# A change to a kernel

A Trainium2 kernel in raw Bass. Each change is traced through the code before it is run; then its result is given, and at the end why.

## The inputs

From the reference program:

~~~python
kernel_name = 'mk_perceiver_d1_seqx_r4_7771d5'
~~~

The reference program's inputs, by name, type and shape:

~~~text
x: float32 [64, 64, 256]
ctx_768: float32 [64, 256, 192]
L0_xattn_Wq: float32 [256, 1024]
L0_xattn_Wk: float32 [192, 1024]
L0_xattn_Wv: float32 [192, 1024]
L0_xattn_Wo: float32 [1024, 256]
L0_xattn_bo: float32 [256]
L0_attn_wq: float32 [1024, 256]
L0_attn_wk: float32 [1024, 256]
L0_attn_wv: float32 [1024, 256]
L0_attn_wo: float32 [256, 1024]
L0_ffn_router_kernel_DE: float32 [256, 8]
L0_ffn_kernel_gating_EDF: float32 [8, 256, 512]
L0_ffn_kernel_up_EDF: float32 [8, 256, 512]
L0_ffn_kernel_down_EFD: float32 [8, 512, 256]
~~~

## The kernel

This version passes the check below. Parts that the changes do not touch are left out, as marked.

~~~python
from contextlib import ExitStack
import concourse.bass as bass
from concourse import mybir
ALU = mybir.AluOpType
ACT = mybir.ActivationFunctionType
AX_X = mybir.AxisListType.X
F32 = mybir.dt.float32
F32R = mybir.dt.float32r
P = 128
HEAD = 64
MIN_TILES = 5
EPS = 1e-5
MASKED = -1e30
DMA = 16
def wait(eng, sem, value):
    if isinstance(value, int) and value <= 0:
        return
    eng.wait_ge(sem, value)
def f32(ap):
    return ap.bitcast(F32)
def split_hi_act(nc, hi, src, scale=None):
    if scale is None:
        return nc.scalar.copy(hi, src)
    return nc.scalar.mul(hi, src, scale)
def round_pool(nc, hi, src, zero):
    return nc.gpsimd.tensor_tensor(hi, src, zero[:].to_broadcast(list(src.shape)), ALU.add)
def split_lo_dve(nc, lo, src, hi, scale=None):
    if scale is None:
        return nc.vector.tensor_tensor(lo, src, f32(hi), ALU.subtract)
    return nc.vector.scalar_tensor_tensor(out=lo, in0=src, scalar=scale, in1=f32(hi),
                                          op0=ALU.mult, op1=ALU.subtract)
def three_pass(pe, out, pairs, skip=False):
    for i, (lhs, rhs) in enumerate(pairs):
        mm = pe.matmul(out, lhs, rhs, start=(i == 0), stop=(i == len(pairs) - 1))
    return mm
def hi_lo(a_hi, a_lo, b_hi, b_lo):
    return [(a_hi, b_hi), (a_lo, b_hi), (a_hi, b_lo)]
def layer_kernel(nc, x, ctx_t, wq, wk, wv, wo, bo, sq, sk, sv, so, router, w_gate, w_up, w_down, out):
    NTOK, D = x.shape
# ... lines 40 to 44 left out
    E = wq.shape[1]
    PAIRS = E // P
# ... lines 47 to 50 left out
    HALF = 512
    SCALE = HEAD ** -0.5
    assert REM == HEAD and DC == 2 and PAIRS == 8 and HALF == 2 * J and E == 2 * HALF
    with ExitStack() as root:
        def sem(name):
            return root.enter_context(nc.semaphore(name))
        def sbuf(stack, name, shape, dt=F32):
            return stack.enter_context(nc.sbuf_tensor(name, shape, dt))
        def psum(stack, name, shape=(P, HALF)):
# ... lines 60 to 63 left out
        class Weights:
# ... lines 65 to 71 left out
            def split_hi(self, act, n):
                dmas, stage, hi, lo = self.jobs[n]
                act.wait_ge(self.loaded[n], DMA * len(dmas))
                split_hi_act(nc, hi, stage).then_inc(self.his, 1)
            def split_lo(self, dve, n):
                dmas, stage, hi, lo = self.jobs[n]
                dve.wait_ge(self.his, n + 1)
                split_lo_dve(nc, lo, stage, hi).then_inc(self.los, 1)
            def wait_split(self, eng, jobs):
                eng.wait_ge(self.los, jobs)
# ... lines 82 to 113 left out
            nc.gpsimd.tensor_tensor(ln["rstd"][:], ln["veps"][:], neg_half[:], ALU.pow).then_inc(ln["s_rstd"], 1)
        def ln_apply(dve, ln, g, into=None):
            dve.wait_ge(ln["s_rstd"], g + 1)
            for u in range(2):
                dst = ln["xn"][:, u, :] if into is None else into[:, 2 * g + u, :]
                nc.vector.tensor_scalar(dst, ln["rows"](g, u), ln["mv"][:, u, 0:1],
                                        ln["rstd"][:, u:u + 1], ALU.subtract, ALU.mult).then_inc(ln["s_xn"], 1)
        MAX_TILES = 2 * TILES + 1 + (EXPERTS - 2) * MIN_TILES
        SLOT_TILES = MAX_TILES + 1
        ROW = D + EXPERTS
        acc = nc.dram_tensor("acc", (NTOK + P, D), F32, kind="Internal").ap()
        xn_dram = nc.dram_tensor("xn", (NTOK + P, ROW), F32, kind="Internal").ap()
        x_mid = nc.dram_tensor("x_mid", (NTOK, D), F32, kind="Internal").ap()
        x_mid_rows = x_mid.rearrange("(t p) d -> p t d", p=P)
        s_blank = sem("pad_rows_zeroed")
        s_x = sem("x_first_loaded")
        x_dram = x.rearrange("(t p) d -> p t d", p=P)
        s_const = sem("const_ready")
        CONSTS = 4
        def make_consts(pool):
            nc.gpsimd.memset(ident[:], 0.0).then_inc(s_const, 1)
            nc.gpsimd.memset(neg_half[:], -0.5).then_inc(s_const, 1)
            nc.gpsimd.memset(zero[:], 0.0).then_inc(s_const, 1)
            pool.wait_ge(s_const, 3)
            nc.gpsimd.affine_select(out=ident[:], in_=ident[:], compare_op=ALU.not_equal, fill=1.0, base=0,
                                    pattern=[[-1, P]], channel_multiplier=1).then_inc(s_const, 1)
            pool.wait_ge(s_const, CONSTS)
        with ExitStack() as ph:
            SLOTS = 3
            x_ring = sbuf(ph, "x_ring", [P, SLOTS, 2, D])
            bo_b = sbuf(ph, "bo_b", [P, D])
            wq_hi, wq_lo = pair_of(ph, "wq", DC * E)
            wkt_hi, wkt_lo = pair_of(ph, "wkt", 2 * PAIRS * 2 * P)
            wv_hi, wv_lo = pair_of(ph, "wv", E)
            wv_rem = sbuf(ph, "wv_rem", [P, E], F32R)
            wo_hi, wo_lo = pair_of(ph, "wo", PAIRS * D)
            ctx_raw = sbuf(ph, "ctx_raw", [P, 2, 2, HALF])
            cx_hi = sbuf(ph, "cx_hi", [P, 2, HALF], F32R)
            cx_lo = sbuf(ph, "cx_lo", [P, 2, HALF], F32R)
            cr_hi = sbuf(ph, "cr_hi", [P, 2, HALF], F32R)
            cr_lo = sbuf(ph, "cr_lo", [P, 2, HALF], F32R)
            q_sb = sbuf(ph, "q_sb", [P, 2, 2, 2 * P], F32R)
            qk_hi = sbuf(ph, "qk_hi", [P, PAIRS, 2, 4, 2, HEAD], F32R)
# ... lines 157 to 163 stand in the diff
            xt_lo = sbuf(ph, "xt_lo", [P, DC, 2 * P], F32R)
            nmax = sbuf(ph, "nmax", [P, 4, 2])
            rsum = sbuf(ph, "rsum", [P, 4, 2])
            rinv = sbuf(ph, "rinv", [P, 4, 2])
            ln = ln_buffers(ph, "x", lambda g, u: x_ring[:, g % SLOTS, u, :])
            flat = lambda a: a.rearrange("p k j -> p (k j)")
            p_flat, pt_flat = flat(p_sb[:]), flat(pt_sb[:])
            wk_stage = [v_sb[:, 2 * c:2 * c + 2, HALF:E] for c in range(2)]
            wo_stage = pt_flat
            wk_twice = flat(ctx_raw[:, 1]).rearrange("p (k c h r d) -> p k c h r d", k=2, c=2, h=2, r=2)
            weights = Weights("x", plain_jobs(wq, wq_hi, wq_lo, [pt_flat[:, i * E:(i + 1) * E] for i in range(2)])
                              + [([(p_flat[:, 0:E], wv[0:P, :])], p_flat[:, 0:E], wv_hi[:], wv_lo[:]),
                                 ([(p_flat[0:REM, E:2 * E], wv[P:C, :]), (p_flat[REM:P, E:2 * E], wv[P:C, :])],
                                  p_flat[:, E:2 * E], wv_rem[:], wv_rem[:])]
                              + plain_jobs(wo, wo_hi, wo_lo, [wo_stage[:, i * E:(i + 1) * E] for i in range(2)]))
            Q_SPLIT, V_SPLIT, O_SPLIT = 2, 4, 6
            EARLY_WK, WARM = 5, 24
            ODD_PROJ, EVEN_PROJ = {0: 0, 1: 1, 2: 2, 4: 3, 6: 4}, {0: 5, 2: 6, 4: 7}
            ODD_UNIT = {(1, False): 0, (1, True): 1, (2, True): 2, (3, False): 3, (3, True): 4,
                        (4, True): 5, (5, True): 6, (6, True): 7, (7, True): 8}
            qk_ps = psum(ph, "qk_ps")
            v_ps = psum(ph, "v_ps")
            s_ps = [psum(ph, f"s_ps{i}") for i in range(2)]
            t_ps = psum(ph, "t_ps")
            o_ps = psum(ph, "o_ps")
            m_ps = psum(ph, "m_ps")
            y_ps = psum(ph, "y_ps")
            s_bo, s_next = sem("x_bo_loaded"), sem("x_second_loaded")
            s_more, s_kept = sem("x_more_loaded"), sem("x_kept")
            s_raw = [sem(f"x_ctx_loaded{i}") for i in range(2)]
            s_ctx, s_rem = sem("x_ctx_split"), sem("x_ctx_rem_split")
            s_wk, wk_dup, wk_mm, wk_hi_done, wk_done = sem("x_wk_loaded"), sem("x_wk_doubled"), sem("x_wk_mm"), sem("x_wk_hi"), sem("x_wk_split")
            qk_mm, qk_hi_done, qk_done = sem("x_qk_mm"), sem("x_qk_hi"), sem("x_qk_split")
            v_mm, v_done = sem("x_v_mm"), sem("x_v_copied")
            q_mm, q_hi_done, q_done = sem("x_q_mm"), sem("x_q_hi"), sem("x_q_split")
            xt_mm, xt_hi_done, xt_done = sem("x_xt_mm"), sem("x_xt_hi"), sem("x_xt_split")
            s_mm, max_done, exp_done = sem("x_s_mm"), sem("x_max"), sem("x_exp")
            rinv_done, norm_done = sem("x_rinv"), sem("x_norm")
            t_mm, t_done = sem("x_t_mm"), sem("x_t_copied")
# ... lines 203 to 208 stand in the diff
                with eng.Fori(1, GROUPS - 1) as g:
                    for u in range(2):
                        tile(2 * g + u, u, first=False, last=False, look=True)
                for u in range(2):
                    tile(TILES - 2 + u, u, first=False, last=(u == 1), look=False)
                tile(TILES, 0, first=False, last=False, look=False, drain=True)
            def wk_bank(pair):
                return s_ps[pair % 2] if pair < EARLY_WK else o_ps
            def projection(t, u, p, first, look, drain):
                if first:
                    return (p + 1, p + 1) if p + 1 < PAIRS else None
                if u == 1 and look and p in ODD_PROJ:
                    return PAIRS * (t // 2 + 1) + ODD_PROJ[p], ODD_PROJ[p]
                if u == 0 and not drain and p in EVEN_PROJ:
                    return PAIRS * (t // 2) + EVEN_PROJ[p], EVEN_PROJ[p]
                return None
            def absorption(t, u, p, first, look, drain, late):
                if first:
                    return p, p, int(late), 0
                if u == 1 and look and (p, late) in ODD_UNIT:
                    i = ODD_UNIT[p, late]
                    return PAIRS * (t // 2 + 1) + i // 2, i // 2, i % 2, PAIRS * t + 1 + i // 2
                if u == 0 and not drain and late and p < PAIRS - 1:
                    i = PAIRS + 1 + p
                    return PAIRS * (t // 2) + i // 2, i // 2, i % 2, PAIRS * t - PAIRS + 1 + i // 2
                return None
            def unit_behind(t, u, p, first, look, drain):
                if first or drain:
                    return None
                if p:
                    return absorption(t, u, p - 1, False, look, False, True)
                return absorption(t - 1, 1, PAIRS - 1, False, True, False, True) if u == 0 else None
            block = ph.enter_context(nc.Block())
            @block.sync
            def _(sp):
                def load(t, u):
                    wait(sp, s_ctx, 3 * (t - 1))
                    wait(sp, s_rem, t - 1)
                    sp.dma_start(ctx_raw[:, u, 0, :], ctx_t[t, 0:P, :]).then_inc(s_raw[u], DMA)
                    sp.dma_start(ctx_raw[0:REM, u, 1, :], ctx_t[t, P:C, :]).then_inc(s_raw[u], DMA)
                    sp.dma_start(ctx_raw[REM:P, u, 1, :], ctx_t[t, P:C, :]).then_inc(s_raw[u], DMA)
                def load_x(g):
# ... lines 251 to 259 left out
                for n in range(Q_SPLIT):
                    weights.load(sp, n)
                load(0, 0)
                for n in range(Q_SPLIT, V_SPLIT):
                    weights.load(sp, n)
                sp.dma_start(x_ring[:, 1], x_dram[:, 2:4, :]).then_inc(s_next, DMA)
                weights.wait_split(sp, Q_SPLIT)
                for n in range(V_SPLIT, O_SPLIT):
                    weights.load(sp, n)
# ... lines 269 to 285 left out
            def _(pool):
# ... lines 287 to 321 left out
                def double_wk(pair):
                    wait(pool, wk_mm, pair - 1)
                    for c in range(2):
                        cols = slice(pair % 4 * P, (pair % 4 + 1) * P)
                        heads = wk_stage[c][:, pair // 4, cols].rearrange("p (h d) -> p h d", h=2)
                        nc.gpsimd.tensor_copy(wk_twice[:, pair % 2, c],
                                              heads.unsqueeze(2).to_broadcast([P, 2, 2, HEAD])).then_inc(wk_dup, 1)
# ... lines 329 to 338 left out
            def _(pe):
# ... lines 340 to 345 left out
                def absorb(m, pair, h, two_banks):
# ... lines 347 to 349 left out
                    for c in range(2):
                        cols = slice((2 * pair + h) * 2 * P + c * P, (2 * pair + h) * 2 * P + (c + 1) * P)
                        mm = three_pass(pe, bank[:, c * 2 * P:(c + 1) * 2 * P], [
                            (wkt_hi[:, cols], q_sb[:, pair % 2, h, :]), (wkt_lo[:, cols], q_sb[:, pair % 2, h, :])])
                    mm.then_inc(qk_mm, 1)
                def turn_x(g):
                    pe.wait_ge(ln["s_xn"], 2 * g + 2)
                    wait(pe, q_done, PAIRS * g)
                    for d in range(DC):
                        for u in range(2):
                            mm = pe.transpose(m_ps[:, (2 * d + u) * P:(2 * d + u + 1) * P],
                                              ln["xn"][:, u, d * P:(d + 1) * P], ident[:])
                    mm.then_inc(xt_mm, 1)
                def values(n, u, p):
# ... lines 364 to 366 left out
                    c = slice(half * HALF, (half + 1) * HALF)
                    three_pass(pe, v_ps[:], hi_lo(cx_hi[:, u, rows], cx_lo[:, u, rows], wv_hi[:, c], wv_lo[:, c]) + [
                        (cr_hi[:, u, rows], wv_rem[:, c]), (cr_lo[:, u, rows], wv_rem[:, c])]).then_inc(v_mm, 1)
                def turn_wk(pair):
                    bank = wk_bank(pair)
                    wait(pe, wk_done, pair - 1)
                    pe.wait_ge(wk_dup, 2 * pair + 2)
                    for h in range(2):
                        for c in range(2):
                            mm = pe.transpose(bank[:, (2 * h + c) * P:(2 * h + c + 1) * P],
                                              wk_twice[:, pair % 2, c, h].rearrange("p r d -> p (r d)"), ident[:])
                    mm.then_inc(wk_mm, 1)
                def scores(t, u, p, n, w):
# ... lines 380 to 385 left out
                    for b in range(2):
# ... lines 387 to 389 left out
                        mm = three_pass(pe, s_ps[1 - w][:, keys], hi_lo(
                            main_hi, main_lo, cx_hi[:, up, keys], cx_lo[:, up, keys]) + [
                            (rest, cr_hi[:, up, keys]), (rest, cr_lo[:, up, keys])])
                    mm.then_inc(s_mm, 1)
                def tile(t, u, first, last, look, drain=False):
                    for p in range(PAIRS):
                        n = PAIRS * t + p
                        cur, w = not drain, p % 2
                        proj = projection(t, u, p, first, look, drain)
                        early, late = [absorption(t, u, p, first, look, drain, k) for k in (False, True)]
                        if first:
                            pe.wait_ge(wk_done, p + 1)
                            absorb(*early[:3], two_banks=True)
                        if first and p == 1:
                            pe.wait_ge(s_ctx, 3)
                            pe.wait_ge(s_rem, 1)
                        if (not first if p < LAG_S else cur):
                            scores(t, u, p, n, w)
                        if first:
                            absorb(*late[:3], two_banks=True)
                            if EARLY_WK + p < PAIRS:
                                turn_wk(EARLY_WK + p)
                        if proj is not None:
                            if u == 1 and p == 0:
                                pe.wait_ge(xt_done, t // 2 + 2)
                            project_q(*proj)
                        if first:
                            if p == 1:
                                weights.wait_split(pe, V_SPLIT)
                            for k in ((p - 1, p) if p == PAIRS - 1 else (p - 1,) if p else ()):
                                values(k, u, k)
                        elif cur:
                            if p == 0:
                                pe.wait_ge(s_ctx, 3 * t + 3)
                                pe.wait_ge(s_rem, t + 1)
                            values(n, u, p)
                        if early is not None and not first:
                            absorb(*early[:3], two_banks=False)
                        if p == PAIRS - 1 and u == 0 and look:
                            turn_x(t // 2 + 1)
                        if (not first if p < LAG_T else cur):
                            pe.wait_ge(norm_done, n - 2)
                            wait(pe, t_done, n - 3)
                            for k in range(4):
# ... lines 434 to 460 stand in the diff
                                    ot_hi[:, q, :], ot_lo[:, q, :], wo_hi[:, q * D:(q + 1) * D],
                                    wo_lo[:, q * D:(q + 1) * D])]).then_inc(y_mm, 1)
                        if late is not None and not first:
                            absorb(*late[:3], two_banks=False)
                pe.wait_ge(s_const, CONSTS)
                for _ in range(WARM):
                    pe.matmul(y_ps[0:16, 0:16], ident[:, 0:16], ident[:, 0:16], start=True, stop=True)
                turn_x(0)
                for pair in range(EARLY_WK):
                    turn_wk(pair)
                weights.wait_split(pe, Q_SPLIT)
                pe.wait_ge(xt_done, 1)
                project_q(0, 0)
                run_tiles(pe, tile)
            def q_rows(h):
# ... lines 476 to 486 stand in the diff
            def _(act):
                def q_hi(m, pair):
                    act.wait_ge(q_mm, m + 1)
                    wait(act, qk_mm, 2 * (m - 1))
                    for h in range(2):
                        r = q_rows(h)
                        split_hi_act(nc, q_sb[r, pair % 2, h, :], m_ps[r, 0:2 * P], SCALE).then_inc(q_hi_done, 1)
                def absorbed_hi(m, pair, h, used, two_banks):
                    bank = y_ps if two_banks and h else qk_ps
                    act.wait_ge(qk_mm, 2 * m + h + 1)
                    wait(act, s_mm, used)
                    split_hi_act(nc, qk_hi[:, pair, :, :, h, :],
                                 bank[:].rearrange("p (c t q) -> p c t q", c=2, t=4)).then_inc(qk_hi_done, 1)
                def xt_hi_copy(g):
                    act.wait_ge(xt_mm, g + 1)
                    wait(act, q_mm, PAIRS * g)
                    split_hi_act(nc, xt_hi[:].rearrange("p d t -> p (d t)"), m_ps[:]).then_inc(xt_hi_done, 1)
                def keep_values(n, t, p):
                    act.wait_ge(v_mm, n + 1)
                    wait(act, pv_mm, PAIRS * t - (4 if p < 4 else 0))
                    nc.scalar.copy(v_sb[:, p % 4, p // 4 * HALF:(p // 4 + 1) * HALF], v_ps[:]).then_inc(v_done, 1)
                def wk_hi_copy(pair):
                    act.wait_ge(wk_mm, pair + 1)
                    split_hi_act(nc, wkt_part(wkt_hi, pair), wk_bank(pair)[:]).then_inc(wk_hi_done, 1)
                def tile(t, u, first, last, look, drain=False):
                    for p in range(PAIRS):
                        n = PAIRS * t + p
                        cur, w = not drain, p % 2
                        proj = projection(t, u, p, first, look, drain)
                        early, late = [absorption(t, u, p, first, look, drain, k) for k in (False, True)]
                        behind = unit_behind(t, u, p, first, look, drain)
                        if behind is not None:
                            absorbed_hi(*behind, two_banks=False)
                        if first:
                            absorbed_hi(*early, two_banks=True)
                            absorbed_hi(*late, two_banks=True)
                            if EARLY_WK + p < PAIRS:
                                wk_hi_copy(EARLY_WK + p)
                        if proj is not None:
                            q_hi(*proj)
                        if (not first if p < LAG_S else cur):
                            act.wait_ge(max_done, n)
                            wait(act, t_mm, n - 4)
                            if first and p == 1:
                                weights.wait_split(act, V_SPLIT)
                            k = (p - 1) % 4
                            for b in range(2):
                                ex = nc.scalar.activation(p_sb[:, k, b * J:(b + 1) * J], s_ps[1 - w][:, b * J:(b + 1) * J],
                                                          ACT.Exp, bias=nmax[:, k, b:b + 1], scale=1.0,
                                                          accum_out=rsum[:, k, b:b + 1])
                            ex.then_inc(exp_done, 1)
                        if first:
                            if 1 <= p < 3:
                                weights.split_hi(act, V_SPLIT + p - 1)
                            for k in ((p - 1, p) if p == PAIRS - 1 else (p - 1,) if p else ()):
                                keep_values(k, t, k)
                        elif cur:
                            keep_values(n, t, p)
                        if early is not None and not first:
# ... lines 546 to 556 stand in the diff
                for n in range(V_SPLIT):
                    weights.split_hi(act, n)
                q_hi(0, 0)
                run_tiles(act, tile)
            @block.vector
            def _(dve):
                def q_lo(m, pair):
                    dve.wait_ge(q_hi_done, 2 * m + 2)
                    for h in range(2):
                        r = q_rows(h)
                        lo = split_lo_dve(nc, q_sb[q_rows(1 - h), pair % 2, h, :], m_ps[r, 0:2 * P],
                                          q_sb[r, pair % 2, h, :], SCALE)
                    lo.then_inc(q_done, 1)
                def absorbed_lo(m, pair, h, two_banks):
                    bank = y_ps if two_banks and h else qk_ps
                    dve.wait_ge(qk_hi_done, 2 * m + h + 1)
                    split_lo_dve(nc, qk_lo[:, pair, :, h, :], four(bank[:, 0:2 * P]), qk_hi[:, pair, 0, :, h, :])
                    rest = qk_hi[REM:P, pair, 1, :, h, :]
                    split_lo_dve(nc, rest, four(bank[REM:P, 2 * P:4 * P]), rest).then_inc(qk_done, 1)
                def xt_lo_copy(g):
                    dve.wait_ge(xt_hi_done, g + 1)
                    split_lo_dve(nc, xt_lo[:].rearrange("p d t -> p (d t)"), m_ps[:],
                                 xt_hi[:].rearrange("p d t -> p (d t)")).then_inc(xt_done, 1)
                def wk_lo_copy(pair):
                    dve.wait_ge(wk_hi_done, pair + 1)
                    split_lo_dve(nc, wkt_part(wkt_lo, pair), wk_bank(pair)[:], wkt_part(wkt_hi, pair)).then_inc(wk_done, 1)
                def tile(t, u, first, last, look, drain=False):
                    for p in range(PAIRS):
                        n = PAIRS * t + p
                        cur, w = not drain, p % 2
                        proj = projection(t, u, p, first, look, drain)
                        early, late = [absorption(t, u, p, first, look, drain, k) for k in (False, True)]
                        behind = unit_behind(t, u, p, first, look, drain)
                        if first:
                            absorbed_lo(*early[:3], two_banks=True)
                        if (not first if p < LAG_S else cur):
                            dve.wait_ge(s_mm, n)
                            nc.vector.tensor_reduce(nmax[:, (p - 1) % 4, :], s_ps[1 - w][:].rearrange("p (b j) -> p b j", b=2),
                                                    AX_X, ALU.max, negate=True).then_inc(max_done, 1)
                        if behind is not None:
                            absorbed_lo(*behind[:3], two_banks=False)
                        if first:
                            absorbed_lo(*late[:3], two_banks=True)
                            if EARLY_WK + p < PAIRS:
                                wk_lo_copy(EARLY_WK + p)
                        if proj is not None:
                            q_lo(*proj)
                        if early is not None and not first:
                            absorbed_lo(*early[:3], two_banks=False)
                        if first and 1 <= p < 3:
                            weights.split_lo(dve, V_SPLIT + p - 1)
                        if p == PAIRS - 1 and u == 0 and look:
# ... lines 609 to 623 stand in the diff
                            nc.vector.tensor_tensor(row, y_ps[:, 0:D], row, ALU.add).then_inc(y_added, 1)
                        if p == 6 and not last and not drain:
                            rem_lo(t + 1, 1 - u)
                        if p == (3 if first else 0) and u == 0 and look:
                            if first:
                                dve.wait_ge(s_next, DMA)
                            else:
                                dve.wait_ge(s_more, DMA * (t // 2))
                            ln_stats(dve, ln, t // 2 + 1)
                        if p == (5 if first else 2) and u == 0 and look:
                            wait(dve, xt_mm, t // 2 + 1)
                            ln_apply(dve, ln, t // 2 + 1)
                def rem_lo(t, u):
                    dve.wait_ge(s_ctx, 3 * t + 2)
                    split_lo_dve(nc, cr_lo[:, u, :], ctx_raw[:, u, 1, :], cr_hi[:, u, :]).then_inc(s_rem, 1)
                def split_wv_rem():
                    dve.wait_ge(weights.his, V_SPLIT)
                    split_lo_dve(nc, wv_rem[REM:P, :], p_flat[REM:P, E:2 * E], wv_rem[REM:P, :]).then_inc(weights.los, 1)
                dve.wait_ge(s_x, DMA)
                ln_stats(dve, ln, 0)
                ln_apply(dve, ln, 0)
                xt_lo_copy(0)
                for pair in range(EARLY_WK):
                    wk_lo_copy(pair)
                for n in range(Q_SPLIT + 1):
                    weights.split_lo(dve, n)
                rem_lo(0, 0)
                q_lo(0, 0)
                split_wv_rem()
                run_tiles(dve, tile)
        x_sb = sbuf(root, "x_sb", [P, TILES, D])
        mask = sbuf(root, "mask", [P, 4, P])
        blank = sbuf(root, "blank", [P, ROW])
        s_mask, s_mid = sem("mask_ready"), [sem("s_x_first_loaded"), sem("s_x_rest_loaded")]
        X_FIRST = 4
        of_self = lambda g, u: x_sb[:, 2 * g + u, :]
        xn_sb = sbuf(root, "f_xn", [P, TILES, D])
        s_xn_stored, s_acc_stored = sem("f_xn_stored"), sem("f_acc_stored")
        r_raw = sbuf(root, "r_raw", [P, DC, EXPERTS])
        r_hi = sbuf(root, "r_hi", [P, DC, P], F32R)
        r_lo = sbuf(root, "r_lo", [P, DC, P], F32R)
        s_router, s_rz, s_rh, s_rl = sem("router_loaded"), sem("router_zeroed"), sem("router_hi"), sem("router_split")
        with ExitStack() as ph:
# ... lines 667 to 677 left out
            sm_sb = sbuf(ph, "sm_sb", [P, 2, HALF])
            p_sb = sbuf(ph, "sp_sb", [P, 4, HALF])
            pt_sb = sbuf(ph, "spt_sb", [P, 4, HALF])
            ot_hi = sbuf(ph, "sot_hi", [P, PAIRS, 2 * P], F32R)
            ot_lo = sbuf(ph, "sot_lo", [P, PAIRS, 2 * P], F32R)
# ... lines 683 to 690 left out
            weights = Weights("s", plain_jobs(sq, wq_hi, wq_lo, flat_halves(p_flat))
                              + plain_jobs(sk, wk_hi, wk_lo, [b.rearrange("p k j -> p (k j)") for b in (sm_sb[:], pt_sb[:, 0:2])])
                              + plain_jobs(sv, wv_hi, wv_lo, [v_sb[:, i, :] for i in range(2)])
                              + plain_jobs(so, wo_hi, wo_lo, [pt_sb[:, 2:4].rearrange("p k j -> p (k j)"), stage[:]]))
            Q_SPLIT, K_SPLIT, V_SPLIT, O_SPLIT = 2, 4, 6, 8
# ... lines 696 to 698 left out
            t_ps = psum(ph, "st_ps")
            o_ps = psum(ph, "so_ps")
# ... lines 701 to 707 left out
            t_mm, t_done = sem("s_t_mm"), sem("s_t_copied")
            pv_mm, ot_hi_done, ot_done = sem("s_pv_mm"), sem("s_ot_hi"), sem("s_ot_split")
            y_mm, y_added = sem("s_y_mm"), sem("s_y_added")
            LAG_S, LAG_EXP, LAG_NORM, LAG_T, LAG_PV = 1, 2, 3, 4, 5
# ... lines 712 to 722 left out
            def _(sp):
                sp.dma_start(x_sb[:, 0:X_FIRST, :], x_mid_rows[:, 0:X_FIRST, :]).then_inc(s_mid[0], DMA)
                for n in range(O_SPLIT):
                    weights.load(sp, n)
# ... lines 727 to 738 left out
            def _(pool):
# ... lines 740 to 761 left out
                nc.gpsimd.memset(mask[HEAD:P, :, 0:HEAD], MASKED).then_inc(s_mask, 1)
# ... lines 763 to 767 left out
            def _(pe):
                def turn_x(g):
                    pe.wait_ge(ln["s_xn"], 2 * g + 2)
                    wait(pe, v_done, 4 * g - 2)
                    for d in range(DC):
                        for u in range(2):
                            mm = pe.transpose(v_ps[:, (2 * d + u) * P:(2 * d + u + 1) * P],
                                              ln["xn"][:, u, d * P:(d + 1) * P], ident[:])
                    mm.then_inc(xt_mm, 1)
                def group(g, x, first, look, look2=False, drain=False):
                    for p in range(PAIRS):
                        n = PAIRS * g + p
                        cur, w = not drain, p % 2
                        if cur:
                            if p == 0:
                                if first:
                                    weights.wait_split(pe, K_SPLIT)
                                pe.wait_ge(xt_done, g + 1)
                            wait(pe, qk_done, n - 1)
                            for i, (hi, lo) in enumerate(((wq_hi, wq_lo), (wk_hi, wk_lo))):
                                mm = three_pass(pe, qk_ps[w][:, i * 2 * P:(i + 1) * 2 * P], [
# ... lines 789 to 791 left out
                            mm.then_inc(qk_mm, 1)
                        if (not first if p < LAG_S else cur):
                            wait(pe, qk_done, n)
                            wait(pe, sm_done, n - 2)
                            for u in range(2):
                                keys = lambda kbd: kbd[:, 1 - w, u, :, :].rearrange("p h j -> p (h j)")
                                rows = slice(u * P, (u + 1) * P)
                                mm = three_pass(pe, s_ps[1 - w][:, u * 2 * P:(u + 1) * 2 * P], hi_lo(
                                    qt_hi[:, 1 - w, rows], qt_lo[:, 1 - w, rows], keys(kbd_hi), keys(kbd_lo)))
                            mm.then_inc(s_mm, 1)
                        if p == 3 and look:
                            turn_x(g + 1)
                        if (not first if p < LAG_T else cur):
                            pe.wait_ge(norm_done, n - 3)
                            wait(pe, t_done, n - 4)
                            for k in range(4):
                                mm = pe.transpose(t_ps[:, k * P:(k + 1) * P],
                                                  p_sb[:, (p - 4) % 4, k * P:(k + 1) * P], ident[:])
                            mm.then_inc(t_mm, 1)
                        if w == 0 and (not first if p < LAG_PV else cur):
                            pe.wait_ge(t_done, n - 4)
                            if p or not first:
                                wait(pe, v_done, 4 * g + (2 if p >= LAG_PV else -2 if p == 0 else 0))
                            wait(pe, ot_done, PAIRS // 2 * g + (p - 6) // 2)
                            for q in ((p - 6) % PAIRS, (p - 5) % PAIRS):
                                for u in range(2):
                                    for h in range(2):
                                        k, c = 2 * u + h, (2 * (q % 2) + u) * P
                                        mm = pe.matmul(o_ps[h * HEAD:(h + 1) * HEAD, c:c + P],
                                                       v_sb[:, u, q * P + h * HEAD:q * P + (h + 1) * HEAD],
                                                       pt_sb[:, q % 4, k * P:(k + 1) * P], start=True, stop=True)
                            mm.then_inc(pv_mm, 2)
                        if cur and w == 0:
# ... lines 825 to 827 left out
                            if p == 0 and first:
                                weights.wait_split(pe, V_SPLIT)
                            if p == 4 and look:
                                pe.wait_ge(xt_done, g + 2)
                            three_pass(pe, v_ps[:], [
                                o for d in range(DC) for o in hi_lo(
                                    xt_hi[:, x, d, rows], xt_lo[:, x, d, rows],
                                    wv_hi[:, d * E + half * HALF:d * E + (half + 1) * HALF],
                                    wv_lo[:, d * E + half * HALF:d * E + (half + 1) * HALF])]).then_inc(v_mm, 1)
                        if w == 1 and (cur if p > LAG_PV + 1 else not first):
                            r = (p - 7) % PAIRS // 2
                            if first:
                                weights.wait_split(pe, O_SPLIT)
                            pe.wait_ge(ot_done, PAIRS // 2 * g + (p - 7) // 2 + 1)
                            if r == 0:
                                wait(pe, y_added, g)
                            for u in range(2):
                                tok = slice(u * P, (u + 1) * P)
                                for q in (2 * r, 2 * r + 1):
                                    c = slice(q * D, (q + 1) * D)
                                    for k, (a, m) in enumerate(hi_lo(ot_hi[:, q, tok], ot_lo[:, q, tok], wo_hi[:, c], wo_lo[:, c])):
                                        mm = pe.matmul(y_ps[:, u * D:(u + 1) * D], a, m, start=(q == 0 and u == 0 and k == 0),
                                                       stop=(q == PAIRS - 1 and k == 2), skip_group_check=True)
                            if r == 3:
                                mm.then_inc(y_mm, 1)
                turn_x(0)
                run_groups(pe, group)
            def k_part(kbd, w, h):
                r = slice(h * HEAD, (h + 1) * HEAD)
                return (qk_ps[w][r, 2 * P:4 * P].rearrange("p (u j) -> p u j", u=2), kbd[r, w, :, h, :])
            @block.scalar
            def _(act):
                def xt_hi_copy(g, x):
                    act.wait_ge(xt_mm, g + 1)
                    wait(act, v_mm, 4 * (g - 1))
                    split_hi_act(nc, xt_hi[:, x].rearrange("p d t -> p (d t)"), v_ps[:]).then_inc(xt_hi_done, 1)
                def group(g, x, first, look, look2=False, drain=False):
                    for p in range(PAIRS):
                        n = PAIRS * g + p
                        cur, w = not drain, p % 2
                        if cur:
                            act.wait_ge(qk_mm, n + 1)
                            wait(act, s_mm, n - 1)
                            split_hi_act(nc, qt_hi[:, w, :], qk_ps[w][:, 0:2 * P], SCALE).then_inc(qk_hi_done, 1)
                            for h in range(2):
                                src, dst = k_part(kbd_hi, w, h)
                                split_hi_act(nc, dst, src).then_inc(qk_hi_done, 1)
                        if (not first if p < LAG_EXP else cur):
# ... lines 876 to 878 left out
                            if first and p == 2:
                                weights.wait_split(act, Q_SPLIT)
# ... lines 881 to 885 left out
                        if first and p == 3:
                            for i in range(2):
                                weights.split_hi(act, V_SPLIT + i)
# ... lines 889 to 893 left out
                        if cur and w == 0:
                            act.wait_ge(v_mm, 4 * g + p // 2 + 1)
                            wait(act, pv_mm, PAIRS * g - (4 if p < 4 else 0))
                            if first and p == 0:
                                weights.wait_split(act, V_SPLIT)
                            nc.scalar.copy(v_sb[:, p // 2 % 2, p // 4 * HALF:(p // 4 + 1) * HALF], v_ps[:]).then_inc(v_done, 1)
                        if w == 0 and (not first if p < LAG_PV else cur):
                            q = (p - 5) % PAIRS
                            act.wait_ge(pv_mm, n - 4)
                            if p >= LAG_PV:
                                wait(act, y_mm, g)
                            split_hi_act(nc, ot_hi[:, q - 1:q + 1, :].rearrange("p a t -> p (a t)"),
                                         o_ps[:]).then_inc(ot_hi_done, 1)
                xt_hi_copy(0, 0)
                for n in range(V_SPLIT):
                    weights.split_hi(act, n)
# ... lines 910 to 912 left out
            def _(dve):
                def xt_lo_copy(g, x):
                    dve.wait_ge(xt_hi_done, g + 1)
                    split_lo_dve(nc, xt_lo[:, x].rearrange("p d t -> p (d t)"), v_ps[:],
                                 xt_hi[:, x].rearrange("p d t -> p (d t)")).then_inc(xt_done, 1)
                def group(g, x, first, look, look2=False, drain=False):
                    for p in range(PAIRS):
                        n = PAIRS * g + p
                        cur, w = not drain, p % 2
                        if cur:
                            dve.wait_ge(qk_hi_done, 3 * n + 3)
                            split_lo_dve(nc, qt_lo[:, w, :], qk_ps[w][:, 0:2 * P], qt_hi[:, w, :], SCALE)
                            for h in range(2):
                                src, dst = k_part(kbd_lo, w, h)
                                lo = split_lo_dve(nc, dst, src, k_part(kbd_hi, w, h)[1])
                            lo.then_inc(qk_done, 1)
                        if (not first if p < LAG_NORM else cur):
                            dve.wait_ge(exp_done, n - 2)
                            nc.vector.reciprocal(rinv[:, (p - 3) % 4, :], rsum[:, (p - 3) % 4, :]).then_inc(rinv_done, 1)
                        if (not first if p < LAG_T else cur):
                            dve.wait_ge(t_mm, n - 3)
                            wait(dve, pv_mm, n - 7)
                            nc.vector.tensor_copy(pt_sb[:, p % 4, :], t_ps[:]).then_inc(t_done, 1)
                        if (not first if p < LAG_S else cur):
# ... lines 937 to 943 left out
                        if first and p == 3:
                            for i in range(2):
                                weights.split_lo(dve, V_SPLIT + i)
# ... lines 947 to 951 left out
                        if w == 0 and (not first if p < LAG_PV else cur):
                            q = (p - 5) % PAIRS
                            dve.wait_ge(ot_hi_done, PAIRS // 2 * g + (p - 4) // 2)
                            split_lo_dve(nc, ot_lo[:, q - 1:q + 1, :].rearrange("p a t -> p (a t)"), o_ps[:],
                                         ot_hi[:, q - 1:q + 1, :].rearrange("p a t -> p (a t)")).then_inc(ot_done, 1)
# ... lines 957 to 977 left out
                for n in range(V_SPLIT):
                    weights.split_lo(dve, n)
# ... lines 980 to 984 left out
def moe(nc, sem, sbuf, psum, xn_sb, xn_dram, s_xn_stored, ident, r_hi, r_lo, w_gate, w_up, w_down, acc,
        s_acc_stored, s_blank, SLOT_TILES, out):
    _, TILES, D = xn_sb.shape
# ... lines 988 to 1002 left out
    with ExitStack() as ph:
# ... lines 1004 to 1021 left out
        with ExitStack() as rt:
# ... lines 1023 to 1106 left out
            def _(pe):
                def turn_x(g):
                    wait(pe, xt_l, g - 1)
                    for d in range(DC):
                        for u in range(2):
                            mm = pe.transpose(xt_ps[g % 2][:, (2 * d + u) * P:(2 * d + u + 1) * P],
                                              xn_sb[:, 2 * g + u, d * P:(d + 1) * P], ident[:])
                    mm.then_inc(xt_mm, 1)
# ... lines 1115 to 1121 left out
                def turn_logits(g):
                    pe.wait_ge(lt_done, g + 1)
                    wait(pe, lg_done, g - 1)
                    for u in range(2):
                        mm = pe.transpose(lg_ps[g % 2][:, u * P:(u + 1) * P], lt_sb[:, g % 2, u * P:(u + 1) * P], ident[:])
                    mm.then_inc(lg_mm, 1)
# ... lines 1128 to 1144 left out
            def _(act):
                for i in range(GROUPS + 1):
                    if i < GROUPS:
                        act.wait_ge(xt_mm, i + 1)
                        wait(act, lt_mm, i - 1)
                        split_hi_act(nc, xt_hi[:, i % 2].rearrange("p d t -> p (d t)"), xt_ps[i % 2][:]).then_inc(xt_h, 1)
# ... lines 1151 to 1160 left out
            def _(dve):
                V = nc.vector
                for i in range(GROUPS + 3):
                    if 1 <= i < GROUPS + 1:
                        g = i - 1
                        dve.wait_ge(xt_h, g + 1)
                        split_lo_dve(nc, xt_lo[:, g % 2].rearrange("p d t -> p (d t)"), xt_ps[g % 2][:],
# ... lines 1168 to 1254 left out
        with ExitStack() as ex:
# ... lines 1256 to 1357 left out
            def _(pe):
                def turn_x(i):
                    pe.wait_ge(s_moved, i + 1)
                    wait(pe, xt_l, i)
                    for d in range(DC):
                        mm = pe.transpose(xt_ps[:, d * P:(d + 1) * P], xs_sb[:, d * P:(d + 1) * P], ident[:])
                    mm.then_inc(xt_mm, 1)
                def turn_h(i):
                    wait(pe, h_done, i + 1)
                    wait(pe, ht_l, i)
                    for f in range(FC):
                        mm = pe.transpose(ht_ps[:, f * P:(f + 1) * P], h_sb[:, f * P:(f + 1) * P], ident[:])
                    mm.then_inc(ht_mm, 1)
# ... lines 1371 to 1403 left out
            def _(act):
                def step(i):
                    act.wait_ge(xt_mm, i + 1)
                    wait(act, u_mm, i)
                    split_hi_act(nc, xt_hi[:], xt_ps[:, 0:D]).then_inc(xt_h, 1)
# ... lines 1409 to 1413 left out
                def ht_hi_copy(i):
                    act.wait_ge(ht_mm, i + 1)
                    wait(act, y_mm, i)
                    split_hi_act(nc, ht_hi[:], ht_ps[:]).then_inc(ht_h, 1)
# ... lines 1418 to 1422 left out
                def tile(i, before, e, e_before, piece):
# ... lines 1424 to 1426 left out
                    if piece is not None:
# ... lines 1428 to 1430 left out
                        split_hi_act(nc, w_hi[:, (e + 1) % 2, cut], raw[:, cut]).then_inc(s_whi, 1)
# ... lines 1432 to 1440 left out
            def _(dve):
# ... lines 1442 to 1448 left out
                def xt_lo_copy(i):
                    dve.wait_ge(xt_h, i + 1)
                    split_lo_dve(nc, xt_lo[:], xt_ps[:, 0:D], xt_hi[:]).then_inc(xt_l, 1)
# ... lines 1452 to 1456 left out
                def ht_lo_copy(i):
                    dve.wait_ge(ht_h, i + 1)
                    split_lo_dve(nc, ht_lo[:], ht_ps[:], ht_hi[:]).then_inc(ht_l, 1)
                def tile(i, before, e, e_before, piece):
# ... lines 1461 to 1464 left out
                    if piece is not None:
                        dve.wait_ge(s_whi, PIECES * (e + 1) + piece + 1)
                        cut = slice(piece * CUT, (piece + 1) * CUT)
                        split_lo_dve(nc, w_lo[:, (e + 1) % 2, cut], raw[:, cut], w_hi[:, (e + 1) % 2, cut]).then_inc(s_wlo, 1)
# ... lines 1469 to 1476 left out
def kernel(**inputs):
# ... lines 1478 to 1482 left out
    B, S, D = x.shape
# ... lines 1484 to 1505 left out
~~~

## The check

Each version is built for the chip and then run in the instruction-level simulator with its race detector on. The run must end, and the outputs must be finite and agree with the reference within bounds. A version can fail by a data race, a semaphore race, a deadlock, NaN or inf, wrong values, a read of memory that it has not written, or a refusal by the build. The simulator fills memory that was never written with NaN and refuses most reads of bytes that still belong to an earlier tile. The race detector takes semaphore waits and drains, with what follows from them, as order. Queue order serves between TensorE's matmuls and transposes, except in the row-tile case below; on another engine it does not order a compute instruction's write after an earlier compute instruction's read, whatever the distance. It also counts as data races, when nothing orders them, two engines on one PSUM bank and 32-partition quadrant, reads included; two matmuls from different row tiles of one tiling mode into one bank and quadrant; and two Pool instructions in which different Q7 cores both read or both write the same 16 partitions, the cores being counted from each operand's start partition. A wait on an engine's compute instruction covers its earlier compute instructions. Most reads of SBUF or PSUM bytes last written under another tensor's name are refused, padding included.

## Change 1, to the kernel above

~~~diff
--- before.py
+++ after.py
@@ -157,7 +157,7 @@
             qk_lo = sbuf(ph, "qk_lo", [P, PAIRS, 4, 2, HEAD], F32R)
             v_sb = sbuf(ph, "v_sb", [P, 4, E])
             p_sb = sbuf(ph, "p_sb", [P, 4, HALF])
-            pt_sb = sbuf(ph, "pt_sb", [P, 4, HALF])
+            pt_sb = sbuf(ph, "pt_sb", [P, 5, HALF])
             ot_hi = sbuf(ph, "ot_hi", [P, PAIRS, P], F32R)
             ot_lo = sbuf(ph, "ot_lo", [P, PAIRS, P], F32R)
             xt_hi = sbuf(ph, "xt_hi", [P, DC, 2 * P], F32R)
@@ -203,6 +203,7 @@
             pv_mm, ot_hi_done, ot_done = sem("x_pv_mm"), sem("x_ot_hi"), sem("x_ot_split")
             y_mm, y_added, bo_added = sem("x_y_mm"), sem("x_y_added"), sem("x_bo_added")
             LAG_S, LAG_T, LAG_PV = 1, 3, 4
+            PT_SLOT = (3, 0, 1, 2, 4, 0, 1, 2)
             def run_tiles(eng, tile):
                 for u in range(2):
                     tile(u, u, first=(u == 0), last=False, look=True)
@@ -434,27 +435,25 @@
                                 mm = pe.transpose(t_ps[:, k * P:(k + 1) * P],
                                                   p_sb[:, (p - 3) % 4, k * P:(k + 1) * P], ident[:])
                             mm.then_inc(t_mm, 1)
-                        if w == 1 and (not first if p < LAG_PV else cur):
+                        if p % 4 == 3 and (not first if p < LAG_PV else cur):
                             pe.wait_ge(t_done, n - 3)
                             pe.wait_ge(v_done, PAIRS * t + (4 if p >= LAG_PV else 0))
-                            wait(pe, ot_done, PAIRS // 2 * t + (p - 5) // 2 - 1)
-                            if first and p == LAG_PV + 1:
-                                pe.wait_ge(wk_done, PAIRS)
-                            for q in ((p - 5) % PAIRS, (p - 4) % PAIRS):
+                            wait(pe, ot_done, 2 * t - (1 if p < LAG_PV else 0))
+                            for q in range((p + 1) % PAIRS, (p + 1) % PAIRS + 4):
                                 for b in range(2):
                                     for j in range(2):
                                         k = 2 * b + j
-                                        c = (4 * ((p - 5) // 2 % 2) + 2 * (q % 2) + b) * HEAD
+                                        c = (2 * (q % 4) + b) * HEAD
                                         for h in range(2):
                                             mm = pe.matmul(o_ps[h * HEAD:(h + 1) * HEAD, c:c + HEAD],
                                                            v_sb[:, k, q * P + h * HEAD:q * P + (h + 1) * HEAD],
-                                                           pt_sb[:, q % 4, k * P + h * HEAD:k * P + (h + 1) * HEAD],
+                                                           pt_sb[:, PT_SLOT[q], k * P + h * HEAD:k * P + (h + 1) * HEAD],
                                                            start=(j == 0), stop=(j == 1))
-                            mm.then_inc(pv_mm, 2)
+                            mm.then_inc(pv_mm, 4)
                         if p == 4 and not first:
                             if isinstance(t, int) and t == 1:
                                 weights.wait_split(pe, O_SPLIT)
-                            pe.wait_ge(ot_done, PAIRS // 2 * t)
+                            pe.wait_ge(ot_done, 2 * t)
                             wait(pe, y_added, t - 1)
                             three_pass(pe, y_ps[:, 0:D], [
                                 x for q in range(PAIRS) for x in hi_lo(
@@ -476,11 +475,8 @@
                 return slice(h * HEAD, (h + 1) * HEAD)
             def four(a):
                 return a.rearrange("p (t q) -> p t q", t=4)
-            def o_half(p):
-                c = (p - 5) // 2 % 2 * 2 * P
-                return o_ps[:, c:c + 2 * P]
-            def ot_part(ot, q):
-                return ot[:, q - 1:q + 1, :].rearrange("p a t -> p (a t)")
+            def ot_part(ot, p):
+                return ot[:, (p + 1) % PAIRS:(p + 1) % PAIRS + 4, :].rearrange("p a t -> p (a t)")
             def wkt_part(wkt, pair):
                 return wkt[:, pair * 4 * P:(pair + 1) * 4 * P]
             @block.scalar
@@ -546,11 +542,11 @@
                             absorbed_hi(*early, two_banks=False)
                         if p == PAIRS - 1 and u == 0 and look:
                             xt_hi_copy(t // 2 + 1)
-                        if w == 1 and (not first if p < LAG_PV else cur):
+                        if p % 4 == 3 and (not first if p < LAG_PV else cur):
                             act.wait_ge(pv_mm, n - 3)
                             if p >= LAG_PV:
                                 wait(act, y_mm, t)
-                            split_hi_act(nc, ot_part(ot_hi, (p - 4) % PAIRS), o_half(p)).then_inc(ot_hi_done, 1)
+                            split_hi_act(nc, ot_part(ot_hi, p), o_ps[:]).then_inc(ot_hi_done, 1)
                 xt_hi_copy(0)
                 for pair in range(EARLY_WK):
                     wk_hi_copy(pair)
@@ -609,15 +605,16 @@
                             xt_lo_copy(t // 2 + 1)
                         if (not first if p < LAG_T else cur):
                             dve.wait_ge(t_mm, n - 2)
-                            wait(dve, pv_mm, n - 6)
-                            nc.vector.tensor_copy(pt_sb[:, (p - 3) % 4, :], t_ps[:]).then_inc(t_done, 1)
+                            wait(dve, pv_mm, PAIRS * t - (0 if p >= LAG_PV else 4))
+                            if first and p == LAG_T:
+                                weights.wait_split(dve, O_SPLIT)
+                            nc.vector.tensor_copy(pt_sb[:, PT_SLOT[(p - 3) % PAIRS], :], t_ps[:]).then_inc(t_done, 1)
                         if (not first if p < LAG_S else cur):
                             dve.wait_ge(exp_done, n)
                             nc.vector.reciprocal(rinv[:, (p - 1) % 4, :], rsum[:, (p - 1) % 4, :]).then_inc(rinv_done, 1)
-                        if w == 1 and (not first if p < LAG_PV else cur):
-                            dve.wait_ge(ot_hi_done, PAIRS // 2 * t + (p - 3) // 2)
-                            q = (p - 4) % PAIRS
-                            split_lo_dve(nc, ot_part(ot_lo, q), o_half(p), ot_part(ot_hi, q)).then_inc(ot_done, 1)
+                        if p % 4 == 3 and (not first if p < LAG_PV else cur):
+                            dve.wait_ge(ot_hi_done, 2 * t + (1 if p >= LAG_PV else 0))
+                            split_lo_dve(nc, ot_part(ot_lo, p), o_ps[:], ot_part(ot_hi, p)).then_inc(ot_done, 1)
                         if p == 5 and not first:
                             dve.wait_ge(y_mm, t)
                             row = x_ring[:, (t - 1) // 2 % SLOTS, 1 - u, :]
~~~

### Trace

1. The diff, hunk by hunk.
 - `pt_sb` grows from 4 to 5 slots of 512 fp32.
 - `PT_SLOT = (3, 0, 1, 2, 4, 0, 1, 2)` maps a head pair to its slot.
 - PE: the PV step runs at p = 3 and 7 on four pairs instead of at odd p on two. It touches `t_done`, `v_done`, `ot_done`, `o_ps`, and `pv_mm` (+4). The `wk_done` wait goes, and the y step waits `ot_done` 2t.
 - Helpers: `o_half` goes, and `ot_part` takes p and covers four pairs.
 - ACT: `ot_hi` is copied from the whole of `o_ps` at p = 3 and 7.
 - DVE: the `pt_sb` copy has new `pv_mm` waits, a `wait_split(dve, O_SPLIT)` and new slots. `ot_lo` moves to p = 3 and 7 with new counts.

2. Space. The growth is 2048 bytes per partition, and the phase is nearly full. With D=256, E=1024, PAIRS=8:
 - x_ring 6144, bo_b 1024, wq 16384, wkt 32768, wv 8192, wv_rem 4096, wo 16384: 84992.
 - ctx_raw 8192, cx and cr 16384, q_sb 4096, qk_hi 32768, qk_lo 16384: 162816.
 - v_sb 16384, p_sb 8192, pt_sb 10240, ot 8192, xt 4096, three small tensors 96: 210016.
 - The Trainium skill's SBUF page leaves about 208 KiB, 212992 bytes, so 2976 remain. `ln["xn"]` takes 2048 and `ident` 512, leaving a few hundred bytes for mv, rstd, veps, statistics, `neg_half` and `zero`, each a few dozen bytes. Their declarations are left out, so the fit is close but no excess is visible.

3. Do the PV operands exist when read? Pair 0 is transposed at p=3 of its tile, and `t_done` becomes 8t+1 there.
 - At p=7 the range is q=0..3. `t_done` ≥ n-3 = 8t+4 covers the copies made at p=3..6. `v_done` ≥ 8t+4 covers the first column half, stored for p=0..3.
 - At p=3 the range is q=4..7 of tile t-1. `t_done` ≥ 8t covers the copies up to p=2, and `v_done` ≥ 8t covers the second half.
 - The drain has t=TILES. It runs p=3 only, and `t_done` reaches 8·TILES at its p=2.
 All reads have their producers.

4. Is a slot of `pt_sb` overwritten too early? After p=7 of tile t, `pv_mm` is 8t+4; after p=3 it is 8t.
 - p=3, pair 0, slot 3: the last reader was pair 0 of t-1, at p=7 of t-1. The wait is 8t-4, which matches.
 - p=4,5,6, pairs 1,2,3, slots 0,1,2: the last readers were pairs 5,6,7 of t-1, at p=3 of t. The wait is 8t.
 - p=7, pair 4, slot 4: the last reader was at p=3 of t, and the wait is 8t.
 - p=0,1,2 of t+1, pairs 5,6,7 of tile t, slots 0,1,2: the readers were pairs 1,2,3 at p=7 of t. The wait is 8(t+1)-4 = 8t+4.
 Within one PV group the slots are 3,0,1,2 or 4,0,1,2, all distinct.

5. Staging memory: the wo jobs 4 and 5 lie in `pt_flat` 0:1024 and 1024:2048, which are slots 0-1 and 2-3. The first copy at p=3 of tile 0 now writes slot 3, whose stage DVE read at p=2 in `split_lo`. Queue order does not order that write after the read. The added `weights.wait_split(dve, O_SPLIT)` waits for `los` ≥ 6. The increments are three from jobs 0..2, one from `split_wv_rem` and two from jobs 4 and 5: exactly 6, all issued earlier on DVE. Each lo waits for its hi, so ACT's reads and the load are covered too. No hang comes from it.

6. `o_ps` reuse. The `ot_done` count is 1 after p=7 of tile 0, 2 after p=3 of tile 1, and 3 after its p=7; in general 2t after p=3 and 2t+1 after p=7. PE at p=3 waits 2t-1, the previous p=7. At p=7 it waits 2t, the p=3 of the same tile. So both readers of the bank have finished before each overwrite. ACT reads after `pv_mm` ≥ n-3, which is 8t or 8t+4. DVE reads after `ot_hi_done` ≥ 2t or 2t+1. The three engines take turns, as the PSUM page's bank × quadrant rule asks.

7. The removed `pe.wait_ge(wk_done, PAIRS)`: `o_ps` holds wk pairs 5..7 in tile 0. The first PV is now at p=7 of tile 0, after `if first: pe.wait_ge(wk_done, p + 1)` with p+1 = 8. That line replaces the removed one.

8. Column layout. c = (2(q%4)+b)·64 runs 0..448 and fills 512 columns. `ot_part` gives 0:4 at p=7 and 4:8 at p=3, 512 elements in q, b order, the same layout as the bank. Per column block, the j=0 start and j=1 add for each h finish before the next block starts. The two h groups lie in different quadrants, so a start clears no open sum. The fifth slot adds no new operand shape.

9. `ot_hi` and `ot_lo` against y. The y step of tile t-1 runs at p=4 of t after `ot_done` ≥ 2t, both halves present. ACT's rewrite of 0:4 at p=7 waits `y_mm` ≥ t. Its rewrite of 4:8 at p=3 of t must follow the y read at p=4 of t-1; ACT passed `y_mm` ≥ t-1 at p=7 of t-1. DVE's write follows `ot_hi_done`, which carries this. DVE's earlier read of `ot_hi` is covered by PE's `ot_done` wait before y.

10. `v_sb`: `keep_values` waits 8t-4 for p<4, and the first half was last read at p=7 of t-1. It waits 8t for p≥4, and the second half was last read at p=3 of t. The unchanged line matches the new grouping.

11. Can the longer waits close a cycle? DVE at p=4 needs `pv_mm` 8t. PE's p=3 PV needs DVE's p=2 copy, ACT's stores of t-1, and `ot_done` 2t-1 from t-1. ACT at the end of p=3 needs that same PV. Before it, PE's transpose needs `norm_done` 8t+1, whose reciprocal is at DVE p=1. At p=7, PV needs the copy at p=6, the store of p=3 and the ot split of p=3. All point backwards. In tile 0, DVE has no `pv_mm` wait, and tile 1 p=0 needs 4, given by PE at p=7 of tile 0.

12. Weighing. The riskiest new access is the slot-3 copy over the wo stage at p=3 of tile 0, closed by `weights.wait_split(dve, O_SPLIT)`. The remaining doubt is the narrow SBUF margin with small tensors left out. No race, hang or wrong index follows from the printed lines, so a pass is forecast.

Verdict before the run: it passes the check (chance of passing: 88 in 100).

### Result

The version passed the check. It also gave the right result on a Trainium2 chip.

## Why change 1 passed

A near version was refused by the build:

~~~text
AssertionError: ran out of SBUF while allocating tensor xt_hi (dt.float32r[128, 2, 256]); need 2048B, have 288B (base=229056, top=229344)
  line 1497, in kernel: layer_kernel(nc, *args)
  line 163, in layer_kernel: xt_hi = sbuf(ph, "xt_hi", [P, DC, 2 * P], F32R)
  line 58, in sbuf: return stack.enter_context(nc.sbuf_tensor(name, shape, dt))
~~~

From that version to this one:

~~~diff
--- before.py
+++ after.py
@@ -158,5 +158,5 @@
             v_sb = sbuf(ph, "v_sb", [P, 4, E])
             p_sb = sbuf(ph, "p_sb", [P, 4, HALF])
-            pt_sb = sbuf(ph, "pt_sb", [P, PAIRS, HALF])
+            pt_sb = sbuf(ph, "pt_sb", [P, 5, HALF])
             ot_hi = sbuf(ph, "ot_hi", [P, PAIRS, P], F32R)
             ot_lo = sbuf(ph, "ot_lo", [P, PAIRS, P], F32R)
@@ -204,4 +204,5 @@
             y_mm, y_added, bo_added = sem("x_y_mm"), sem("x_y_added"), sem("x_bo_added")
             LAG_S, LAG_T, LAG_PV = 1, 3, 4
+            PT_SLOT = (3, 0, 1, 2, 4, 0, 1, 2)
             def run_tiles(eng, tile):
                 for u in range(2):
@@ -447,5 +448,5 @@
                                             mm = pe.matmul(o_ps[h * HEAD:(h + 1) * HEAD, c:c + HEAD],
                                                            v_sb[:, k, q * P + h * HEAD:q * P + (h + 1) * HEAD],
-                                                           pt_sb[:, q, k * P + h * HEAD:k * P + (h + 1) * HEAD],
+                                                           pt_sb[:, PT_SLOT[q], k * P + h * HEAD:k * P + (h + 1) * HEAD],
                                                            start=(j == 0), stop=(j == 1))
                             mm.then_inc(pv_mm, 4)
@@ -605,6 +606,8 @@
                         if (not first if p < LAG_T else cur):
                             dve.wait_ge(t_mm, n - 2)
-                            wait(dve, pv_mm, n - 10)
-                            nc.vector.tensor_copy(pt_sb[:, (p - 3) % PAIRS, :], t_ps[:]).then_inc(t_done, 1)
+                            wait(dve, pv_mm, PAIRS * t - (0 if p >= LAG_PV else 4))
+                            if first and p == LAG_T:
+                                weights.wait_split(dve, O_SPLIT)
+                            nc.vector.tensor_copy(pt_sb[:, PT_SLOT[(p - 3) % PAIRS], :], t_ps[:]).then_inc(t_done, 1)
                         if (not first if p < LAG_S else cur):
                             dve.wait_ge(exp_done, n)
~~~

Merging the PV step to four pairs lengthens the life of some `pt_sb` slots, so space and slot reuse pull against each other. The near version gave each pair its own slot, `[P, PAIRS, HALF]`, 16384 bytes per partition. The build stopped at `xt_hi`: "need 2048B, have 288B (base=229056, top=229344)". That is a limit of the chip's memory, reported by the message.

`pt_sb = sbuf(ph, "pt_sb", [P, 5, HALF])` takes 10240 bytes, 6144 less. The base before `xt_hi` becomes 222912 and leaves 6432. `xt_hi`, `xt_lo`, the three `[P, 4, 2]` tensors and `ln["xn"]` take 2048 + 2048 + 96 + 2048, which leaves 192 for the small norm buffers.

Five slots are safe here through `PT_SLOT` and the new waits. Pairs 1 to 3 share slots 0 to 2 with pairs 5 to 7. `wait(dve, pv_mm, PAIRS * t - (0 if p >= LAG_PV else 4))` asks 8t at p = 4 to 7 and 8t-4 at p = 0 to 3, the counts at which the old readers have finished. In the first tile, slot 3 still lies over the `wo` stage; `weights.wait_split(dve, O_SPLIT)` needs all 6 `los` increments first. The near run never reached these orders, so their removal is not run.

The trace in hindsight. The forecast was right. Steps 4 and 5 decided the ordering, and step 2 the space that the near version lacked. A false number in step 2: "so 2976 remain". The message's top is 229344, 32 below 224 KiB (229376), so with the 16 KiB scratch taken off the room is at most 212960, and 212960 - 210016 = 2944, so at most 2944 remain. Step 2's total of 210016 recounts exactly. Its "a few dozen bytes" for the small tensors rested on left-out lines; the passing build settles that they fit. Steps 3 to 11 recount correctly: `t_done` 8t+4 and 8t, `pv_mm` 8t-4 and 8t, `ot_done` 2t-1 and 2t, `los` 6. The run settles the doubts about deadlock in step 11.

To carry over. When a change batches a consumer and adds buffer slots in a nearly full SBUF phase, add up the bytes of the whole phase, then check for each reused slot that the writer's wait reaches the count of the last reader, including any weight stage laid over the same slots.
